# A change to a kernel

A Trainium2 kernel in Tile. Each change is traced through the code before it is run; then its result is given, and at the end why.

## The inputs

From the reference program:

~~~python
kernel_name = 'mk_adaln_d1_jaxref_r4_69b49a'
~~~

The reference program's inputs, by name, type and shape:

~~~text
L0_attn_out: float32 [4, 2048, 256]
L0_attn_Ww: float32 [256, 256]
L0_attn_Wr: float32 [256, 256]
L0_attn_decay: float32 [4]
L0_attn_log_alpha: float32 [4]
L0_ffn_w1_w: float32 [1024, 256]
L0_ffn_w1_s: float32 [1024]
L0_ffn_w2_w: float32 [1024, 256]
L0_ffn_w2_s: float32 [1024]
L0_ffn_h1_w: float32 [1024, 1024]
L0_ffn_h1_s: float32 [1024]
L0_ffn_h2_w: float32 [1024, 1024]
L0_ffn_h2_s: float32 [1024]
L0_ffn_w3_w: float32 [256, 1024]
L0_ffn_w3_s: float32 [256]
L0_c: float32 [4, 256]
L0_wmod: float32 [256, 1536]
~~~

## The kernel

This version passes the check below. Parts that the changes do not touch are left out, as marked.

~~~python
from contextlib import ExitStack, contextmanager
import numpy as np
import concourse.bass as bass
import concourse.tile as tile
from concourse import mybir
from concourse._compat import with_exitstack
F32 = mybir.dt.float32
FR = mybir.dt.float32r
BF = mybir.dt.bfloat16
U16 = mybir.dt.uint16
I32 = mybir.dt.int32
AF = mybir.ActivationFunctionType
ALU = mybir.AluOpType
AX = mybir.AxisListType
PSUM = bass.MemoryType.PSUM
DRAM = bass.MemoryType.DRAM
P = 128
C = 64
K = 32
IDENT = 0
KEPT = 128
DIFF, STRICT, PROW, TAIL = (KEPT + n for n in (0, 64, 128, 192))
NCONST = KEPT + 193
# ... lines 24 to 34 left out
def over(ap, dim, n):
    shape = list(ap.shape)
    shape.insert(dim, n)
    return ap.unsqueeze(dim).to_broadcast(shape)
class Engine:
    def __init__(self, eng):
        self.eng, self.last = eng, None
    def __getattr__(self, name):
        make = getattr(self.eng, name)
        def call(*args, **kwargs):
            made = make(*args, **kwargs)
            self.last = made.ins
            return made
        return call
@with_exitstack
def adaln_block_kernel(ctx: ExitStack, tc: tile.TileContext, x_in, ww, wr, decay, log_alpha, w1, w2, h1, h2, w3, scol,
                       s3, c_t, wmod, consts, out):
    nc = tc.nc
    B, T, D = x_in.shape
    H = decay.shape[0]
    HID = w1.shape[1]
    NK, NH = D // P, HID // P
    NS = T // C
    NP = NS // 2
    N = 2 * B * C
    EPS = 1e-5
# ... lines 61 to 63 left out
    def stage():
        with ExitStack() as stack:
            for e in engines:
                if e.last is not None:
                    stack.enter_context(tc.issue_after(e.last))
            yield
    cp = ctx.enter_context(tc.tile_pool(name="const", bufs=1))
    ps2 = ctx.enter_context(tc.tile_pool(name="ps2", bufs=2, space=PSUM))
    ps1 = ctx.enter_context(tc.tile_pool(name="ps1", bufs=1, space=PSUM))
    pf = ctx.enter_context(tc.tile_pool(name="pf", bufs=3, space=PSUM))
    dp = ctx.enter_context(tc.tile_pool(name="dram", bufs=1, space=DRAM))
    kept = cp.tile([P, KEPT], F32, name="kept")
    ident = kept[:, IDENT:IDENT + P]
    wwT = cp.tile([P, NK, D], F32, name="wwT")
    wrT = cp.tile([P, 2, NK, D], F32, name="wrT")
    sc = cp.tile([P, 4, NH], F32, name="sc")
    LT = cp.tile([P, 4, C], F32, name="LT")
    NLT = cp.tile([P, 4, C], F32, name="NLT")
    gpT = cp.tile([P, 2, C], F32, name="gpT")
    gtail = cp.tile([P, H], F32, name="gtail")
    gC = cp.tile([P, 2], F32, name="gC")
    mod = cp.tile([P, 6, 2, D], F32, name="mod")
    half = cp.tile([P, 8], F32, name="half")
    SA, CA, GA, SB, CB, GB = range(6)
    fw1 = cp.tile([P, NK, HID], FR, name="fw1")
    fw2 = cp.tile([P, NK, HID], FR, name="fw2")
    fw3 = cp.tile([P, NH, D], FR, name="fw3")
    flag = cp.tile([1, 1], I32, name="flag")
    ys = [cp.tile([P, 2, D], F32, name=f"y{n}") for n in range(6)]
    rks = [cp.tile([P, 2, D], F32, name=f"rk{n}") for n in range(2)]
    keys = [cp.tile([P, 2, 2, 2, C + 1], F32, name=f"keys{n}") for n in range(2)]
    vs = [cp.tile([P, 2, D], F32, name=f"v{n}") for n in range(2)]
    rkgs = [cp.tile([P, 2, 2, 2, C], F32, name=f"rkg{n}") for n in range(2)]
    xn0 = rkgs[0].rearrange("q p n b t -> q (p n b t)").rearrange("q (n d) -> q n d", n=2)
    wkgs = [cp.tile([P, 2, D], F32, name=f"wkg{n}") for n in range(2)]
    hid = cp.tile([P, 2, D], F32, name="hid")
    IT = cp.tile([P, 2, 8, C], F32, name="IT")
    E = cp.tile([P, 2, 8, C], F32, name="E")
    S = cp.tile([P, 2, 4, C], F32, name="S")
    U = cp.tile([P, K, K], F32, name="U")
    Z = cp.tile([P, 16, K], F32, name="Z")
    Dm = cp.tile([P, 2, 8, K], F32, name="Dm")
    firsts = xn0, Dm.rearrange("q s u i -> q (s u i)").rearrange("q (n d) -> q n d", n=2)
    d1 = dp.tile([4, 2, 8, K, K], F32, name="d1")
    d2 = dp.tile([K, 4, 2, 8, K], F32, name="d2")
    fhs = [dp.tile([NH, P, NH, P], F32, name=f"fh{n}") for n in range(2)]
# ... lines 110 to 113 left out
    ap = ctx.enter_context(tc.tile_pool(name="att", bufs=1))
    st = ctx.enter_context(tc.tile_pool(name="stats", bufs=2))
    def move(out, in_):
        sp.dma_start(out=out, in_=in_)
    def heads(t):
        return t.rearrange("q n (a d) -> q (n a) d", d=C)
    def load(s):
        for b in range(2):
            move(out=ys[s % 6][C * b:C * b + C], in_=x_in[b::2, s * C:(s + 1) * C, :].rearrange("q t d -> t q d"))
    def moments(s, tag="bs"):
        x = ys[s % 6]
        mv = st.tile([P, 2, 2], F32, tag="mv" + tag, name="mv", bufs=2)
        for n in range(2):
            bs = st.tile([P, 6], F32, tag="bs", name="bs")
            dve.bn_stats(bs, x[:, n, :])
            dve.bn_aggr(mv[:, n, :], bs)
        rs = st.tile([P, 2], F32, tag="rs" + tag, name="rs", bufs=2)
        dve.tensor_scalar(rs, mv[:, :, 1], EPS, None, ALU.add)
        pool.tensor_tensor(rs, rs, half[:, 0:2], ALU.pow)
        return mv, rs
    def modulated(to, s, got, shift, scale):
        x, (mv, rs) = ys[s % 6], got
        for n in range(2):
            dve.scalar_tensor_tensor(to[:, n, :], x[:, n, :], mv[:, n, 0:1], mod[:, scale, n, :], ALU.subtract, ALU.mult)
        for n in range(2):
            dve.scalar_tensor_tensor(to[:, n, :], to[:, n, :], rs[:, n:n + 1], mod[:, shift, n, :], ALU.mult, ALU.add)
    def local_hidden(s, hid, got):
        modulated(hid, s, got, SA, CA)
    def local_squares(hid):
        sq = ap.tile([P, 2, D], F32, tag="xn", name="sq")
        act.activation(sq, hid, AF.Square)
        return sq
    def local_sizes(sq):
        rn = st.tile([P, 8], F32, tag="rn", name="rn")
        dve.tensor_reduce(rn, heads(sq), AX.X, ALU.add)
        dve.tensor_scalar(rn, rn, 1e-24, None, ALU.max)
        pool.tensor_tensor(rn, rn, half, ALU.pow)
        return rn
    def local_units(s, hid, rn):
        pool.tensor_tensor(heads(rks[s % 2]), heads(hid), over(rn, 2, C), ALU.mult)
    def local_residual(s, hid):
        x = ys[s % 6]
        t = ap.tile([P, 2, D], F32, tag="tmp", name="gh")
        pool.tensor_tensor(t, hid, mod[:, GA], ALU.mult)
        pool.tensor_tensor(x, x, t, ALU.add)
    def local_keys(s, hid):
        key, rk = keys[s % 2], rks[s % 2]
        tp = ps2.tile([P, 2, 2, 2, P], F32, tag="a2", name="tp")
        for a, src in enumerate((hid, rk)):
            for p in range(2):
                for n in range(2):
                    pe.transpose(tp[:, a, p, n, :], src[:, n, p * P:(p + 1) * P], ident)
        k4, old = (t.rearrange("q p n b t -> q (p n b) t") for t in (key, keys[1 - s % 2]))
        if s > 0:
            act.copy(k4[:, :, 0:1], old[:, :, C:C + 1])
        act.copy(k4[:, :, 1:C + 1], tp[:, 1].rearrange("q p n (b t) -> q (p n b) t", t=C))
        hT = ap.tile([P, 2, 2, P], F32, tag="hT", name="hT")
        act.copy(hT[:, :, 0, :], tp[:, 0, :, 0, :])
        act.copy(hT[:, :, 1, :].rearrange("q p (b t) -> q p b t", t=C)[:, :, ::-1, :],
                 tp[:, 0, :, 1, :].rearrange("q p (b t) -> q p b t", t=C))
        return hT
    def local_reads(s):
        pool.tensor_tensor(rkgs[s % 2].rearrange("q p n b t -> q p (n b) t"),
                           keys[s % 2].rearrange("q p n b t -> q p (n b) t")[:, :, :, 1:C + 1], over(gpT, 2, 4), ALU.mult)
    def local_shift(s):
        rk, wkg = rks[s % 2], wkgs[s % 2]
        for b in range(2):
            if s > 0:
                move(out=wkg[C * b:C * b + 1], in_=rks[1 - s % 2][C * b + C - 1:C * b + C])
            move(out=wkg[C * b + 1:C * b + C], in_=rk[C * b:C * b + C - 1])
    def local_writes(s):
        w4 = wkgs[s % 2].rearrange("q n (a d) -> q n a d", d=C)
        pool.tensor_tensor(w4, w4, over(over(gtail, 1, 2), 3, C), ALU.mult)
    def local_values(s, hT):
        vp = ps1.tile([P, 2, D], F32, tag="a1", name="vp")
        for n in range(2):
            for k in range(NK):
                pe.matmul(vp[:, n, :], lhsT=hT[:, k, n, :], rhs=wwT[:, k, :], start=k == 0, stop=k == NK - 1)
        act.copy(vs[s % 2], vp)
    def local_grams(s, now=True):
        i, key = s % 2, keys[s % 2]
        G = ps2.tile([P, 2, 2, 256], F32, tag="a2", name="G")
        for p in range(2):
            for n in range(2):
                for h in range(2):
                    r = slice(C * h, C * h + C)
                    for b in range(2):
                        pe.matmul(G[C * b:C * b + C, h, p, n * (C + 1):(n + 1) * (C + 1)],
                                  lhsT=key[r, p, n, b, 0:C], rhs=key[r, p, n, b, :], start=True, stop=True)
        g4 = G.rearrange("q h p m -> q (h p) m")[:, :, 0:2 * (C + 1)].rearrange("q a (n t) -> q a n t", t=C + 1)
        def mask(m):
            to, at_, by = ((E, 0, NLT), (IT, 1, LT))[m]
            dve.tensor_tensor(to[:, i].rearrange("q (a n) t -> q a n t", n=2), g4[:, :, :, at_:at_ + C], over(by, 2, 2),
                              ALU.mult)
        if now:
            mask(0)
            mask(1)
        return mask
    def local_begin():
        for b in range(2):
            for k in range(2):
                r = slice(C * b + K * k, C * b + K * k + K)
                move(out=d1[2 * b + k].rearrange("s u j i -> j (s u) i"),
                     in_=E.rearrange("q s u i -> q (s u) i")[r, :, K * k:K * k + K])
        for g in range(2):
            move(out=U[C * g:C * g + C], in_=d1.rearrange("x s u j i -> (x s u) j i"))
        pool.memset(Z, 0.0)
        diag = Z.rearrange("q c i -> q (c i)")
        for g in range(2):
            pool.memset(diag[C * g:C * g + C, g::K + 2], 1.0)
    def local_inverse(j):
        n, w = j // 2 + 1, K - 1 - j
        t = ap.tile([P, 16, K], F32, tag="zt", name="zt")
        dve.tensor_tensor(t[:, 0:n, 0:w], Z[:, 0:n, j:j + 1].to_broadcast([P, n, w]), over(U[:, j, j + 1:K], 1, n),
                          ALU.mult)
        dve.tensor_tensor(Z[:, 0:n, j + 1:K], Z[:, 0:n, j + 1:K], t[:, 0:n, 0:w], ALU.add)
# ... lines 230 to 240 left out
    def local_diagonal():
        E4, D4 = (t.rearrange("q s (a n) i -> q (s a) n i", n=2) for t in (E, Dm))
        dve.transpose(D4[:, :, 0, :], E4[:, :, 0, 0:K])
        for b in range(2):
            dve.transpose(D4[C * b:C * b + K, :, 1, :], E4[C * (1 - b):C * (1 - b) + K, :, 1, 0:K])
    def local_merge1():
        yp = ps2.tile([P, 2, 512], F32, tag="a2", name="yp")
        for i in range(2):
            for u in range(8):
                for b in range(2):
                    a, e, n, m = C * b, C * (b ^ u % 2), u % 2, (4 * i + u // 2) * K
                    pe.matmul(yp[e + K:e + C, n, m:m + K], lhsT=E[a:a + K, i, u, K:C], rhs=Dm[a:a + K, i, u, :],
                              start=True, stop=True)
        Y = ap.tile([P, 2, 8, K], F32, tag="zt", name="Y")
        for b in range(2):
            r = slice(C * b + K, C * b + C)
            act.copy(Y.rearrange("q s (a n) i -> q n (s a) i", n=2)[r],
                     yp[r, :, 0:8 * K].rearrange("q n (a i) -> q n a i", i=K))
        return Y
    def local_merge2(Y):
        ep = ps1.tile([P, 2, 8, K], F32, tag="a1", name="ep")
        for i in range(2):
            for u in range(8):
                for b in range(2):
                    a = C * b
                    pe.matmul(ep[a:a + K, i, u, :], lhsT=Y[a + K:a + C, i, u, :], rhs=E[a + K:a + C, i, u, K:C],
                              start=True, stop=True)
        for b in range(2):
            r = slice(C * b, C * b + K)
            act.copy(E[r, :, :, K:C], ep[r])
    UNITS = [(p, n, h, b) for p in range(2) for n in range(2) for h in range(2) for b in range(2)]
    BY_NH = [(p, n, h, b) for p in range(2) for b in range(2) for n in range(2) for h in range(2)]
    BY_NB = [(p, n, h, b) for p in range(2) for h in range(2) for n in range(2) for b in (1, 0)]
    def at(p, h):
        return slice(P * p + C * h, P * p + C * h + C)
    def rec_state(s):
        key, rkg, v = keys[s % 2], rkgs[s % 2], vs[s % 2]
        R = ps2.tile([P, 2, 512], F32, tag="a2", name="R")
        O = ps2.tile([P, 2, 512], F32, tag="a2", name="O")
        for p, n, h, b in UNITS:
            r, m = slice(C * h, C * h + C), (2 * n + p) * C
            e = C * (b ^ n)
            pe.matmul(R[e:e + C, h, m:m + C], lhsT=key[r, p, n, b, 0:C], rhs=S[r, b, 2 * p + n, :], start=True, stop=True)
        for p, n, h, b in BY_NH:
            r, o, m = slice(C * h, C * h + C), C * (h ^ n), (2 * p + b) * C
            pe.matmul(O[o:o + C, n, m:m + C], lhsT=S[r, b, 2 * p + n, :], rhs=rkg[r, p, n, b, :], start=True, stop=True)
        by = "q n (p h e) -> q h (n p) e"
        dve.tensor_tensor(v.rearrange(by, p=2, h=2), v.rearrange(by, p=2, h=2),
                          R[:, :, 0:256].rearrange("q h (m e) -> q h m e", e=C), ALU.subtract)
        oT = ap.tile([P, 4, 2, C], F32, tag="oT", name="oT", bufs=2)
        act.copy(oT.rearrange("q (p n) b t -> q n p (b t)", n=2), O[:, :, 0:256].rearrange("q n (p c) -> q n p c", p=2))
        return oT
    def rec_values(s):
        v = vs[s % 2]
        V = ps2.tile([P, 2, 512], F32, tag="a2", name="V")
        for p, n, h, b in BY_NB:
            q, e, u = slice(C * b, C * b + C), C * (b ^ n), 4 * h + 2 * p + n
            pe.matmul(V[q, n, at(p, h)], lhsT=E[e:e + C, s % 2, u, :], rhs=v[e:e + C, n, at(p, h)], start=True, stop=True)
        vn = ap.tile([P, 2, D], F32, tag="vn", name="vn")
        act.copy(vn, V[:, :, 0:D])
        return vn
    def rec_update(s, vn, oT):
        wkg = wkgs[s % 2]
        new = ps2.tile([P, 2, 2, 256], F32, tag="a2", name="new")
        OI, SS = new[:, :, 0, :], new[:, :, 1, :]
        for p, n, h, b in UNITS:
            q, m = slice(C * b, C * b + C), (2 * p + n) * C
            pe.matmul(SS[C * h:C * h + C, b, m:m + C], lhsT=wkg[q, n, at(p, h)], rhs=vn[q, n, at(p, h)],
                      start=True, stop=True)
        for p, n, h, b in UNITS:
            q, o, u, m = slice(C * b, C * b + C), C * (h ^ n), 4 * h + 2 * p + n, (2 * p + n) * C
            pe.matmul(OI[o:o + C, b, m:m + C], lhsT=vn[q, n, at(p, h)], rhs=IT[q, s % 2, u, :], start=True, stop=True)
        for p in range(2):
            m = slice(2 * p, 2 * p + 2)
            dve.scalar_tensor_tensor(S[:, :, m, :].rearrange("q b m e -> q b (m e)"),
                                     S[:, :, m, :].rearrange("q b m e -> q b (m e)"), gC[:, p:p + 1],
                                     SS[:, :, p * P:(p + 1) * P], ALU.mult, ALU.add)
        new4 = OI.rearrange("q b (m t) -> q m b t", t=C)
        if oT is None:
            oT = ap.tile([P, 4, 2, C], F32, tag="oT", name="oT", bufs=2)
            dve.tensor_copy(oT, new4)
        else:
            dve.tensor_tensor(oT, new4, oT, ALU.add)
        return oT
    def rec_out(s, oT):
        ap_ = ps1.tile([P, 2, D], F32, tag="a1", name="ap_")
        for n in range(2):
            for p in range(2):
                pe.matmul(ap_[:, n, :], lhsT=oT[:, 2 * p + n].rearrange("q b t -> q (b t)"), rhs=wrT[:, n, p, :],
                          start=p == 0, stop=p == 1)
        return ap_
    def rec_gain(s, ap_, eng=pool):
        y = ys[s % 6]
        t = ap.tile([P, 2, D], F32, tag="ga", name="ga")
        dve.tensor_tensor(t, ap_, mod[:, GA], ALU.mult)
        eng.tensor_tensor(y, y, t, ALU.add)
    def split(to, a, eng=None):
        act.copy(to[0], a)
        (eng or dve).tensor_tensor(to[1], a, to[0].bitcast(F32), ALU.subtract)
    def ffn_norm(s, got, xn=None):
        xn = ap.tile([P, 2, D], F32, tag="xn", name="xn") if xn is None else xn
        modulated(xn, s, got, SB, CB)
        return xn
    def ffn_turn(s, xn, hs, exact):
        tp = ps1.tile([P, NK, 2, P], F32, tag="a1", name="tpf")
# ... lines 346 to 354 left out
    class Ffn:
        GATED, GELU, LAST = 16, 64, 8
        UNITS = GATED + GELU + LAST
        def __init__(self, g, hs, fp, exact):
            self.g, self.a, self.fp, self.exact = g, hs, fp, exact
            self.parts = 2 if exact else 1
            self.next, self.new, self.coming, self.todo, self.lower, self.at = None, [], [], None, [], 0
        def run(self):
            for n, _ in enumerate(self.fractions()):
                while self.lower and self.lower[0][0] <= n:
                    self.lower.pop(0)[1]()
                self.at = n + 1
                yield
        def fractions(self):
            for o in range(NH):
                yield from self.gated(o)
            for layer in range(2):
                for o in range(NH):
                    yield from self.hidden(layer, o)
            yield from self.last()
# ... lines 375 to 382 left out
        def boundary(self, n):
            left = -(n + 1 - self.GATED) % 32
            return 0.92 * left if n >= self.GATED - 4 and 0 < left < 4 else None
        def ring(self, k):
            return self.fp.tile([P, k, P], FR if self.exact else F32, tag="w", name="w", bufs=3)
        def fetch(self, src, o):
            t = self.ring(src.shape[0] // P)
            nc.sync.dma_start(out=t, in_=src[:, o:o + P].rearrange("(k p) o -> p k o", p=P))
            return t
        def acts(self, o):
            if o == 0:
                self.next = self.fp.tile([P, NH, self.parts, N], FR if self.exact else F32, tag="act", name="act")
            to = self.next[:, o, 0, :]
            if self.exact:
                to = self.fp.tile([P, N], F32, tag="raw", name="raw", bufs=4)
            return to
        def done(self, o, to, eng=dve, wait=0):
            if self.exact:
                high, low = (self.next[:, o, n, :] for n in range(2))
                act.copy(high, to)
                self.lower.append((self.at + wait, lambda: eng.tensor_tensor(low, to, high.bitcast(F32), ALU.subtract)))
            if o == NH - 1:
                self.a = self.next
        def product(self, ps, w, units):
            count = w.shape[1] * self.parts
            for m in range(count):
                k, i = divmod(m, self.parts)
                pe.matmul(ps, lhsT=w[:, k, :], rhs=self.a[:, k, i, :], start=m == 0, stop=m == count - 1)
                if (m + 1) * units % count == 0 and m < count - 1:
                    yield
        def gated(self, o):
            pair = []
            for w, src in ((fw1, w1), (fw2, w2)):
                ps = pf.tile([P, N], F32, tag="f", name="ps1")
# ... lines 417 to 427 left out
            if o == NH - 1:
                self.done(o, to, wait=2)
            if o > NH - 4:
                self.stream(o - NH + 3)
            yield
        def stream(self, m):
            if self.exact and m < 2 * NH:
                w = self.ring(NH)
                self.coming.append(w)
                act.dma_start(out=w.bitcast(F32), in_=fhs[m // NH][m % NH])
        def hidden(self, layer, o):
            ps = pf.tile([P, N], F32, tag="f", name="ps2")
            w = self.coming.pop(0) if self.exact else self.fetch((h1, h2)[layer], o * P)
            yield from self.product(ps, w, 4)
            to = self.acts(o)
            act.activation(to, ps, AF.Gelu, scale=sc[:, 2 + layer, o:o + 1])
            self.done(o, to, wait=2)
            self.stream(layer * NH + o + 3)
            yield
        def last(self):
            ps = [pf.tile([P, 2, D], F32, tag="f", name="ps3") for i in range(2)]
            most, count = (NH - 1) * self.parts, NH * self.parts
            def some(i, n, ms):
                at_ = slice((2 * i + n) * P, (2 * i + n + 1) * P)
                for d in (0,) if self.exact else range(0, D, P):
                    w = fw3 if self.exact else self.fetch(w3, d)
                    for m in ms if self.exact else range(count):
                        k, j = divmod(m, self.parts)
                        pe.matmul(ps[i][:, n, d:d + w.shape[2]], lhsT=self.a[:, k, j, at_], rhs=w[:, k, :],
                                  start=m == 0, stop=m == count - 1)
            for i in range(2):
                if self.exact:
                    some(i, 0, range(most))
                yield
                yield
            for i in range(2):
                some(i, 0, range(most, count))
                some(i, 1, range(count))
                t = ap.tile([P, 2, D], F32, tag="gb", name="gb")
                dve.tensor_tensor(t, ps[i], mod[:, GB], ALU.mult)
                self.new.append((2 * self.g + i, t))
                if self.g == NP - 1:
                    self.store(dve)
                yield
                yield
        def store(self, eng):
            s, t = self.new.pop(0)
            y = ys[s % 6]
            eng.tensor_tensor(y, y, t, ALU.add)
            for b in range(2):
                rows = out[b::2, s * C:(s + 1) * C, :].rearrange("q t d -> t q d")
                move(out=rows, in_=y[C * b:C * b + C])
    with tc.tile_pool(name="setup", bufs=1) as su:
        wmv = wmod.rearrange("(k p) o -> p k o", p=P)
        wm = [su.tile([P, NK, 2 * D], F32, name=f"wm{n}") for n in range(3)]
        act.dma_start(out=wm[0], in_=wmv[:, :, 0:2 * D])
        cT = su.tile([P, NK, B], F32, name="cT")
        move(out=cT, in_=c_t.rearrange("(k p) b -> p k b", p=P))
        dec = su.tile([P, 2, H], F32, name="dec")
        move(out=dec[:, 0, :], in_=decay.partition_broadcast(P))
        load(0)
        load(1)
        sk = su.tile([P, NCONST - KEPT], F32, name="sk")
        move(out=sk, in_=consts[:, KEPT:NCONST])
        move(out=kept, in_=consts[:, 0:KEPT])
        move(out=dec[:, 1, :], in_=log_alpha.partition_broadcast(P))
        move(out=wm[1], in_=wmv[:, :, 2 * D:4 * D])
        load(2)
        move(out=wwT, in_=ww.rearrange("(k p) o -> p k o", p=P))
        parts = [(t, w, k) for t, w in ((fw1, w1), (fw2, w2)) for k in range(NK)]
        parts += [(fw3, w3, k) for k in range(0, NH, 4)] + [(fhs[n], w, k) for n, w in enumerate((h1, h2)) for k in range(NH)]
        staged, seen, gone = [], [], []
        def fetch(count):
            for n in range(count):
                t = su.tile([P, HID], F32, tag="st", name="st", bufs=10)
                _, w, k = parts[len(staged)]
                staged.append(t)
                k2 = HID // w.shape[1]
                act.dma_start(out=t.rearrange("q (k o) -> q k o", k=k2),
                              in_=w[P * k:P * (k + k2), :].rearrange("(k p) o -> p k o", p=P))
        bad = pf.tile([1, 512], F32, tag="f", name="bad")
        ones = su.tile([P, 1], BF, name="ones")
        dve.memset(ones, 1.0)
        def look(count):
            for n in range(len(seen), len(seen) + count):
                seen.append(n)
                with stage():
                    low = su.tile([P, HID], BF, tag="low", name="low", bufs=2)
                    act.copy(low, staged[n].bitcast(U16).rearrange("q (o e) -> q o e", e=2)[:, :, 0])
                    for m in range(2):
                        pe.matmul(bad, lhsT=ones, rhs=low[:, 512 * m:512 * m + 512], start=n == 0 and m == 0,
                                  stop=n == len(parts) - 1 and m == 1)
        def keep(count):
            for n in range(count):
                at_ = 6 + len(gone)
                to, w, k = parts[at_]
                gone.append(at_)
                with stage():
                    act.dma_start(out=to[:, :, k, :].rearrange("o p c -> p o c"),
                                  in_=staged[at_].rearrange("q (o c) -> q o c", c=P))
        def bulk(count, more=1):
            for n in range(count):
                look(1)
                keep(1)
                with stage():
                    fetch(min(more, len(parts) - len(staged)))
        def part(at_, n):
            return sk[:, at_ - KEPT:at_ - KEPT + n]
        sg = su.tile([P, NK * B + H], F32, name="sg")
        gam = sg[:, NK * B:]
        act.activation(sg[:, 0:NK * B], cT.rearrange("q k b -> q (k b)"), AF.Sigmoid)
        act.activation(gam, dec[:, 0, :], AF.Sigmoid)
        scT = su.tile([P, NK, B], F32, name="scT")
        dve.tensor_tensor(scT.rearrange("q k b -> q (k b)"), cT.rearrange("q k b -> q (k b)"), sg[:, 0:NK * B], ALU.mult)
        scb = su.tile([P, NK, B, C], F32, name="scb")
        dve.tensor_copy(scb, over(scT, 3, C))
        with stage():
            fetch(8)
        lg = su.tile([P, H], F32, name="lg")
        with stage():
            act.activation(lg, gam, AF.Ln)
        def rows(n, k):
            return scb[:, k, 2 * n:2 * n + 2, :].rearrange("q b t -> q (b t)")
        def modulation(j):
            got = []
            for n in range(2):
                ps = pf.tile([P, 2, D], F32, tag="f", name="ps_mod")
                for k in range(NK):
                    pe.matmul(ps, lhsT=rows(n, k), rhs=wm[j][:, k, :], start=k == 0, stop=k == NK - 1)
                got.append(ps)
            return got
        with stage():
            got = [moments(0), moments(1)]
            for n, ps in enumerate(modulation(0)):
                dve.tensor_copy(mod[:, SA, n, :], ps[:, 0, :])
                dve.tensor_scalar(mod[:, CA, n, :], ps[:, 1, :], 1.0, None, ALU.add)
            lgc = su.tile([P, 2], F32, name="lgc")
# ... lines 565 to 575 left out
        hids = [su.tile([P, 2, D], F32, name=f"hid{n}") for n in range(3)] + [hid]
        def begin(s, got):
            local_hidden(s, hids[s], got)
            sq = ap.tile([P, 2, D], F32, tag="xn", name="sq")
            dve.tensor_tensor(sq, hids[s], hids[s], ALU.mult)
            return local_sizes(sq)
        with stage():
            rn = begin(0, got[0])
            local_units(0, hids[0], rn)
        with stage():
            rn = begin(1, got[1])
            local_units(1, hids[1], rn)
            dve.tensor_tensor(LT, LT, over(part(STRICT, C), 1, 4), ALU.mult)
            dve.tensor_scalar(NLT, LT, -1.0, None, ALU.mult)
        with stage():
            hT0 = local_keys(0, hids[0])
        with stage():
            local_values(0, hT0)
        with stage():
            hT1 = local_keys(1, hids[1])
            masks = [local_grams(0, False), local_grams(1, False)]
        with stage():
            masks[0](0)
            masks[1](0)
        with stage():
            local_begin()
            local_shift(0)
            local_shift(1)
            masks[0](1)
            masks[1](1)
            got = moments(2)
        with stage():
            local_values(1, hT1)
        look(8)
        with stage():
            rn = begin(2, got)
        with stage():
            for n in range(6):
                to, w, k = parts[n]
                k2 = HID // w.shape[1]
                dve.tensor_copy(to[:, k:k + k2, :].rearrange("q k o -> q (k o)"), staged[n])
            local_units(2, hids[2], rn)
        with stage():
            first = su.tile([K, K], F32, name="first")
            act.copy(first, U[P - K:P, 0, :])
            fetch(4)
            move(out=wm[2], in_=wmv[:, :, 4 * D:6 * D])
            load(3)
            move(out=wrT[:, 0], in_=wr.rearrange("(k p) o -> p k o", p=P))
            for h in range(2):
                move(out=wrT[C * (1 - h):C * (1 - h) + C, 1], in_=wr.rearrange("(k h p) o -> h p k o", h=2, p=C)[h])
            s3b = su.tile([P, D], F32, name="s3b")
            move(out=s3b, in_=s3.partition_broadcast(P))
            move(out=sc, in_=scol)
        for j in range(K - 1):
            with stage():
                local_inverse(j)
        alc = su.tile([P, 2, 2], F32, name="alc")
# ... lines 634 to 637 left out
                    act.copy(alc[r, n, :], dec[r, 1, :].rearrange("q (p h) -> q h p", h=2)[:, h ^ n, :])
            act.activation(alc, alc, AF.Exp)
        with stage():
            for n, ps in enumerate(modulation(1)):
                act.copy(mod[:, GA, n, :], ps[:, 0, :])
                act.copy(mod[:, SB, n, :], ps[:, 1, :])
        keep(2)
        with stage():
            hT = local_keys(2, hids[2])
        with stage():
            for n, ps in enumerate(modulation(2)):
                act.activation(mod[:, CB, n, :], ps[:, 0, :], AF.Identity, bias=1.0)
                act.copy(mod[:, GB, n, :], ps[:, 1, :])
        bulk(4, 0)
        def bounded(to):
            ab = su.tile([P, D], F32, tag="size", name="size", bufs=2)
            dve.scalar_tensor_tensor(ab, to, -1.0, to, ALU.mult, ALU.max)
            dve.tensor_scalar(ab, ab, 0.25, None, ALU.max)
            dve.tensor_scalar(to, to, 0.0, 2.0, ALU.is_ge, ALU.mult)
            dve.scalar_tensor_tensor(to, to, -1.0, ab, ALU.add, ALU.mult)
# ... lines 658 to 660 left out
        with stage():
            for n in range(2):
                bounded(mod[:, GA, n, :])
            local_writes(0)
            local_writes(1)
            local_reads(1)
        with stage():
            for n in range(2):
                bounded(mod[:, GB, n, :])
            dve.tensor_tensor(mod[:, GB], mod[:, GB], over(s3b, 1, 2), ALU.mult)
            local_residual(0, hids[0])
        with stage():
            got = moments(3)
            for p in range(2):
                for n in range(2):
                    dve.tensor_scalar(wrT[:, n, p, :], wrT[:, n, p, :], alc[:, n, p:p + 1], None, ALU.mult)
        with stage():
            local_diagonal()
            act.copy(first[:, 0:1], Dm[0:K, 1, 7, K - 1:K])
            fetch(6)
        with stage():
            Y = local_merge1()
        with stage():
            local_merge2(Y)
        bulk(1)
        with stage():
            vn = rec_values(0)
            rn = begin(3, got)
            local_residual(1, hids[1])
        bulk(1)
        with stage():
            oT = rec_update(0, vn, None)
            local_shift(2)
            local_units(3, hid, rn)
        with stage():
            oT1 = rec_state(1)
        bulk(1)
        with stage():
            vn = rec_values(1)
        with stage():
            a = rec_out(0, oT)
        with stage():
            rec_gain(0, a, dve)
        with stage():
            oT = rec_update(1, vn, oT1)
        bulk(1)
        with stage():
            got = moments(0)
            local_values(2, hT)
        with stage():
            hT = local_keys(3, hid)
        with stage():
            a = rec_out(1, oT)
        with stage():
            local_grams(2)
            local_shift(3)
        bulk(1)
        with stage():
            rec_gain(1, a, dve)
        with stage():
            ffn_norm(0, got, firsts[0])
        bulk(len(parts) - len(seen))
        with stage():
            got = moments(1)
            local_grams(3)
        with stage():
            ffn_norm(1, got, firsts[1])
            local_begin()
            local_residual(2, hids[2])
        with stage():
            local_values(3, hT)
            local_reads(3)
            local_writes(2)
            local_writes(3)
            local_residual(3, hid)
        some = su.tile([1, 1], F32, name="some")
        dve.tensor_reduce(some, bad, AX.X, ALU.add)
        dve.tensor_scalar(flag, some, 0.0, None, ALU.is_gt)
    val = nc.values_load(flag, min_val=0, max_val=1)
    COSTS = {"state": (1.05, 0.75, 0.6, (("a2", 2.6), ("a2", 2.6))), "merge1": (0.5, 0, 1.2, (("a2", 2.4),)),
             "merge2": (0.6, 0, 1.2, (("a1", 2.4),)), "V": (0.5, 0, 0.6, (("a2", 1.8),)),
             "update": (1.05, 1.7, 0, (("a2", 3.2),)), "out": (1.55, 0, 0, (("a1", 9.0),)), "gain": (0, 0.75, 0, ()),
             "fmom": (0, 1.3, 0, ()), "norm": (0, 2.0, 0, ()), "turn": (0.45, 0.75, 0.6, (("a1", 2.6),)),
             "mom": (0, 1.3, 0, ()), "hidden": (0, 2.0, 0, ()), "squares": (0, 0, 0.65, ()), "sizes": (0, 0.9, 0, ()),
             "keys": (0.85, 0, 1.7, (("a2", 2.9),)), "values": (1.55, 0, 0.6, (("a1", 2.5),)),
             "gram": (0.6, 1.4, 0, (("a2", 2.7),)), "row": (0, 0.55, 0, ()), "diag": (0, 1.3, 0, ())}
    class Beside:
        RANK = ("diag", "merge1", "merge2", "V", "update", "state1", "gram", "begin", "blocks", "keys", "gain", "out", "fmom",
                "norm", "turn", "units1", "row", "state0", "units0", "sizes", "squares", "shift", "reads", "values",
                "writes", "residual", "hidden", "mom", "load")
        SHARED = {"squares": "sizes", "norm": "turn"}
        APART = ("row", "mom", "hidden", "sizes")
        def __init__(self, exact, fp, done):
            self.exact, self.fp, self.hs, self.had = exact, fp, None, {}
            self.t, self.dve, self.act, self.limit, self.gated, self.taken, self.ahead = 0.0, 0.0, 0.0, None, False, False, False
            self.free = {"a1": [0.0], "a2": [0.0, 0.0]}
            self.done = dict.fromkeys(done, -20.0) | {("begin", 1): -4.0}
            self.todo = []
            for g in range(NP):
                self.pair(g)
            self.todo.sort(key=lambda e: self.RANK.index(f"{e[0][0]}{e[0][1] % 2}" if e[0][0] in ("state", "units") else e[0][0]))
        def add(self, kind, s, what, args, after, to=None):
            if (kind, s) not in self.done:
                self.todo.append(((kind, s), what, args, after, to))
        def step(self, s):
            oT = f"oT{s % 2}"
            self.add("state", s, rec_state, (s,), [("update", s - 1, 2.8), ("out", s - 2, 0), ("reads", s, 2.5)], oT)
            self.add("V", s, rec_values, (s,), [("merge2", s // 2, 4.2), ("state", s, 3.6), ("values", s, 3.5)], "vn")
            self.add("update", s, rec_update, (s, "vn", oT), [("V", s, 2.2), ("writes", s, 2.0)], oT)
            self.add("out", s, rec_out, (s, oT), [("update", s, 4.0), ("gain", s - 1, 0)], "ap")
            self.add("gain", s, rec_gain, (s, "ap"), [("out", s, 1.9), ("residual", s, 3.5)])
            self.add("fmom", s, lambda s: moments(s, "f"), (s,), [("gain", s, 3.0), ("norm", s - 2, 0)], f"fmv{s % 2}")
            self.add("norm", s, ffn_norm, (s, f"fmv{s % 2}"), [("fmom", s, 2.8), ("turn", s - 1, 0)], "xn")
            self.add("turn", s, self.turn, (s, "xn"), [("norm", s, 2.6)] + ([("gated", s // 2 - 1, 0)] if s > 1 else []))
        def local(self, s):
            g = s // 2
            self.add("load", s, load, (s,), [("store", s - 6, 0)] if s > 5 else [])
            self.add("mom", s, moments, (s,), [("load", s, 6.0), ("hidden", s - 1, 0)], "mv")
            self.add("hidden", s, local_hidden, (s, hid, "mv"),
                     [("mom", s, 2.8), ("keys", s - 1, 0), ("residual", s - 1, 1.5)])
            self.add("squares", s, local_squares, (hid,), [("hidden", s, 2.4), ("sizes", s - 1, 0)], "sq")
            self.add("sizes", s, local_sizes, ("sq",), [("squares", s, 1.2)], "rn")
            self.add("units", s, local_units, (s, hid, "rn"), [("sizes", s, 1.5), ("shift", s - 1, 0), ("keys", s - 2, 0)])
            self.add("residual", s, local_residual, (s, hid), [("units", s, 0)])
            self.add("keys", s, local_keys, (s, hid), [("units", s, 4.0), ("values", s - 1, 0), ("gram", s - 2, 0),
                                                       ("state", s - 2, 0), ("reads", s - 2, 0)], "hT")
            self.add("reads", s, local_reads, (s,), [("keys", s, 2.0), ("state", s - 2, 0)])
            self.add("values", s, local_values, (s, "hT"), [("keys", s, 2.4), ("V", s - 2, 0)])
            self.add("shift", s, local_shift, (s,), [("units", s, 3.0), ("update", s - 2, 0)])
            self.add("writes", s, local_writes, (s,), [("shift", s, 4.5)])
            self.add("gram", s, local_grams, (s,), [("keys", s, 2.8), ("V", g * 2 - 1, 0), ("update", g * 2 - 1, 0)])
        def pair(self, g):
            a, b = 2 * g, 2 * g + 1
            if g > 0:
                self.add("diag", g, local_diagonal, (), [("blocks", g, 10.0)])
                self.add("merge1", g, local_merge1, (), [("diag", g, 2.2)], "Y")
                self.add("merge2", g, local_merge2, ("Y",), [("merge1", g, 3.2)])
            self.step(a)
            self.step(b)
            self.local(a)
            self.local(b)
            if g > 0:
                self.add("begin", g, local_begin, (), [("gram", a, 0), ("gram", b, 0)])
                for j in range(K - 1):
                    self.add("row", (g, j), local_inverse, (j,), [("row", (g, j - 1), 0) if j else ("begin", g, 11.0)])
                self.add("blocks", g, local_blocks, (), [("row", (g, K - 2), 1.0)])
        def turn(self, s, xn):
            if s % 2 == 0:
                self.hs = self.fp.tile([P, NK, 2 if self.exact else 1, N], FR if self.exact else F32, tag="hs",
                                       name="hs", bufs=1)
            ffn_turn(s, xn, self.hs, self.exact)
        def ready(self, key, after):
            if key[0] in self.SHARED and self.taken:
                return None
            if any((k, s) not in self.done for k, s, _ in after):
# ... lines 816 to 820 left out
            for on, busy in ((on_dve, self.dve), (on_act, self.act)):
                if on:
                    t = max(t, busy - on_pe - 0.7)
                    if self.limit is not None and max(self.t + on_pe, busy) + on > self.limit:
                        t = max(t, self.limit)
            tiles = [k for k, _ in tiles]
            for k in set(tiles):
                t = max(t, sorted(self.free[k])[tiles.count(k) - 1])
            return t
        def hinders(self, n, soon):
            key = self.todo[n][0]
            kept = self.t, self.dve, self.act, {k: list(v) for k, v in self.free.items()}
            self.takes(key)
            self.t = kept[0]
            late = any(m < n and kept[0] < r < kept[0] + 4 and self.todo[m][0][0] not in self.APART
                       and (self.ready(self.todo[m][0], self.todo[m][3]) or 0) > r + 0.1 for r, m in soon)
            self.t, self.dve, self.act, self.free = kept
            return late
        def takes(self, key):
# ... lines 840 to 842 left out
            for k, time in tiles:
                self.free[k].sort()
                self.free[k][0] = max(start + time, self.dve + 0.3 if on_dve else 0, self.act + 0.3 if on_act else 0)
            if key[0] == "gain":
                self.free["a1"] = [self.dve + 0.3]
        def issue(self, e):
            key, what, args, _, to = e
            self.todo.remove(e)
            with stage():
                got = what(*(self.had[a] if isinstance(a, str) else a for a in args))
            if to:
                self.had[to] = got
            if key[0] in self.SHARED:
                self.taken = True
            if key[0] in self.SHARED.values():
                self.taken = False
            self.done[key] = self.t
            self.takes(key)
        def run(self, until=None):
            while True:
                soon = [(r, n) for n, e in enumerate(self.todo) if (r := self.ready(e[0], e[3])) is not None]
                now = next((n for r, n in soon if r <= self.t and not self.hinders(n, soon)), None)
                if now is not None:
                    self.issue(self.todo[now])
                elif until and until not in self.done:
                    self.t = max(self.t + 0.2, min(soon)[0])
                else:
                    return
        def passed(self, on_pe, on_dve, on_act):
            self.t += on_pe
            if on_dve:
                self.dve = max(self.dve, self.t) + on_dve
            if on_act:
                self.act = max(self.act, self.t) + on_act
    SET_UP = [(kind, s) for s in range(4) for kind in (
        "load", "mom", "hidden", "squares", "sizes", "units", "residual", "keys", "values", "shift", "writes", "gram")]
    SET_UP += [(kind, s) for s in range(2) for kind in ("state", "V", "update", "out", "gain", "fmom", "norm", "turn")]
    SET_UP += [("reads", s) for s in (0, 1, 3)] + [("merge2", 0), ("begin", 1)]
    def steps(exact):
        for e in engines:
            e.last = None
        with tc.tile_pool(name="ffn", bufs=2) as fp:
            beside = Beside(exact, fp, SET_UP)
            for s in range(2):
                with stage():
                    beside.turn(s, firsts[s])
            f = None
            for g in range(NP):
                beside.run(("turn", 2 * g + 1))
                beside.t = max(beside.t, beside.done["turn", 2 * g + 1] + 2.2)
                before, f = f, Ffn(g, beside.hs, fp, exact)
                run, n = f.run(), 0
                while True:
                    with stage():
                        if next(run, run) is run:
                            break
                    beside.passed(*f.cost(n))
                    left, beside.gated = f.boundary(n), n < Ffn.GATED - 1
                    beside.ahead = g > 1
                    beside.limit = None if left is None else beside.t + left
                    if before and n == Ffn.GATED + 1:
                        with stage():
                            before.store(pool)
                        beside.done["store", 2 * g - 1] = beside.t
                    if g < NP - 1 and n == Ffn.UNITS - 3:
                        with stage():
                            f.store(pool)
                        beside.done["store", 2 * g] = beside.t
                    if n == Ffn.GATED - 1:
                        beside.done["gated", g] = beside.t
                    beside.run()
                    n += 1
            assert not beside.todo, beside.todo
    with tc.If(val == 0) as cmp:
        steps(True)
    with cmp.Else():
        steps(False)
def kernel(**inputs):
    import concourse.bacc as _bacc
    from concourse.bass_utils import run_bass_kernel_spmd as _run
    g = {k: np.asarray(v) for k, v in inputs.items()}
    scales = np.stack([g[f"L0_ffn_{k}_s"].reshape(-1, P) for k in ("w1", "w2", "h1", "h2")])
    given = {
        "x": g["L0_attn_out"], "ww": g["L0_attn_Ww"].T, "wr": g["L0_attn_Wr"].T, "decay": g["L0_attn_decay"],
        "log_alpha": g["L0_attn_log_alpha"], "w1": g["L0_ffn_w1_w"].T, "w2": g["L0_ffn_w2_w"].T,
        "h1": g["L0_ffn_h1_w"].T, "h2": g["L0_ffn_h2_w"].T, "w3": g["L0_ffn_w3_w"].T,
        "scol": scales.transpose(2, 0, 1), "s3": g["L0_ffn_w3_s"], "c_t": g["L0_c"].T, "wmod": g["L0_wmod"],
        "consts": constants(),
    }
    nc = _bacc.Bacc("TRN2", target_bir_lowering=False, num_devices=1)
    arrays, args = {}, []
    for name, a in given.items():
        a = np.ascontiguousarray(a)
        arrays[f"in_{name}_dram"] = a
        args.append(nc.dram_tensor(f"in_{name}_dram", a.shape, mybir.dt.from_np(a.dtype), kind="ExternalInput").ap())
    shape = g["L0_attn_out"].shape
    args.append(nc.dram_tensor("out_0_dram", shape, F32, kind="ExternalOutput").ap())
# ... lines 940 to 944 left out
~~~

## The check

Each version is built for the chip and then run in the instruction-level simulator with its race detector on. The run must end, and the outputs must be finite and agree with the reference within bounds. A version can fail by a data race, a semaphore race, a deadlock, NaN or inf, wrong values, a read of memory that it has not written, or a refusal by the build. The simulator fills memory that was never written with NaN and refuses most reads of bytes that still belong to an earlier tile. Tile gives a tile its slot at its first write; tiles of one tag take their slots in the order in which the code first writes them, while other ready work may be reordered; a deadlock over slots is found when the kernel is built.

## Change 1, to the kernel above

~~~diff
--- before.py
+++ after.py
@@ -491,15 +491,14 @@
         move(out=sk, in_=consts[:, KEPT:NCONST])
         move(out=kept, in_=consts[:, 0:KEPT])
         move(out=dec[:, 1, :], in_=log_alpha.partition_broadcast(P))
-        move(out=wm[1], in_=wmv[:, :, 2 * D:4 * D])
         load(2)
         move(out=wwT, in_=ww.rearrange("(k p) o -> p k o", p=P))
         parts = [(t, w, k) for t, w in ((fw1, w1), (fw2, w2)) for k in range(NK)]
         parts += [(fw3, w3, k) for k in range(0, NH, 4)] + [(fhs[n], w, k) for n, w in enumerate((h1, h2)) for k in range(NH)]
-        staged, seen, gone = [], [], []
+        staged, seen, known, gone = [], [], [], []
         def fetch(count):
             for n in range(count):
-                t = su.tile([P, HID], F32, tag="st", name="st", bufs=10)
+                t = su.tile([P, HID], F32, tag="st", name="st", bufs=14)
                 _, w, k = parts[len(staged)]
                 staged.append(t)
                 k2 = HID // w.shape[1]
@@ -510,12 +509,19 @@
         dve.memset(ones, 1.0)
         def look(count):
             for n in range(len(seen), len(seen) + count):
-                seen.append(n)
                 with stage():
-                    low = su.tile([P, HID], BF, tag="low", name="low", bufs=2)
+                    low = su.tile([P, HID], BF, tag="low", name="low", bufs=3)
                     act.copy(low, staged[n].bitcast(U16).rearrange("q (o e) -> q o e", e=2)[:, :, 0])
+                seen.append(low)
+                if len(seen) - len(known) == 3:
+                    counted()
+        def counted():
+            while len(known) < len(seen):
+                n = len(known)
+                known.append(n)
+                with stage():
                     for m in range(2):
-                        pe.matmul(bad, lhsT=ones, rhs=low[:, 512 * m:512 * m + 512], start=n == 0 and m == 0,
+                        pe.matmul(bad, lhsT=ones, rhs=seen[n][:, 512 * m:512 * m + 512], start=n == 0 and m == 0,
                                   stop=n == len(parts) - 1 and m == 1)
         def keep(count):
             for n in range(count):
@@ -525,12 +531,6 @@
                 with stage():
                     act.dma_start(out=to[:, :, k, :].rearrange("o p c -> p o c"),
                                   in_=staged[at_].rearrange("q (o c) -> q o c", c=P))
-        def bulk(count, more=1):
-            for n in range(count):
-                look(1)
-                keep(1)
-                with stage():
-                    fetch(min(more, len(parts) - len(staged)))
         def part(at_, n):
             return sk[:, at_ - KEPT:at_ - KEPT + n]
         sg = su.tile([P, NK * B + H], F32, name="sg")
@@ -542,7 +542,7 @@
         scb = su.tile([P, NK, B, C], F32, name="scb")
         dve.tensor_copy(scb, over(scT, 3, C))
         with stage():
-            fetch(8)
+            fetch(12)
         lg = su.tile([P, H], F32, name="lg")
         with stage():
             act.activation(lg, gam, AF.Ln)
@@ -587,6 +587,7 @@
             local_units(1, hids[1], rn)
             dve.tensor_tensor(LT, LT, over(part(STRICT, C), 1, 4), ALU.mult)
             dve.tensor_scalar(NLT, LT, -1.0, None, ALU.mult)
+        look(2)
         with stage():
             hT0 = local_keys(0, hids[0])
         with stage():
@@ -606,7 +607,8 @@
             got = moments(2)
         with stage():
             local_values(1, hT1)
-        look(8)
+        look(10)
+        counted()
         with stage():
             rn = begin(2, got)
         with stage():
@@ -619,6 +621,7 @@
             first = su.tile([K, K], F32, name="first")
             act.copy(first, U[P - K:P, 0, :])
             fetch(4)
+            move(out=wm[1], in_=wmv[:, :, 2 * D:4 * D])
             move(out=wm[2], in_=wmv[:, :, 4 * D:6 * D])
             load(3)
             move(out=wrT[:, 0], in_=wr.rearrange("(k p) o -> p k o", p=P))
@@ -641,14 +644,15 @@
             for n, ps in enumerate(modulation(1)):
                 act.copy(mod[:, GA, n, :], ps[:, 0, :])
                 act.copy(mod[:, SB, n, :], ps[:, 1, :])
-        keep(2)
+        keep(6)
         with stage():
             hT = local_keys(2, hids[2])
         with stage():
             for n, ps in enumerate(modulation(2)):
                 act.activation(mod[:, CB, n, :], ps[:, 0, :], AF.Identity, bias=1.0)
                 act.copy(mod[:, GB, n, :], ps[:, 1, :])
-        bulk(4, 0)
+        look(4)
+        counted()
         def bounded(to):
             ab = su.tile([P, D], F32, tag="size", name="size", bufs=2)
             dve.scalar_tensor_tensor(ab, to, -1.0, to, ALU.mult, ALU.max)
@@ -678,64 +682,64 @@
             local_diagonal()
             act.copy(first[:, 0:1], Dm[0:K, 1, 7, K - 1:K])
             fetch(6)
+        keep(2)
         with stage():
             Y = local_merge1()
+            local_residual(1, hids[1])
         with stage():
             local_merge2(Y)
-        bulk(1)
         with stage():
             vn = rec_values(0)
             rn = begin(3, got)
-            local_residual(1, hids[1])
-        bulk(1)
         with stage():
             oT = rec_update(0, vn, None)
             local_shift(2)
             local_units(3, hid, rn)
+            local_residual(2, hids[2])
+        look(2)
         with stage():
             oT1 = rec_state(1)
-        bulk(1)
         with stage():
             vn = rec_values(1)
         with stage():
             a = rec_out(0, oT)
+        look(1)
         with stage():
             rec_gain(0, a, dve)
         with stage():
             oT = rec_update(1, vn, oT1)
-        bulk(1)
         with stage():
             got = moments(0)
+            a = rec_out(1, oT)
+            local_shift(3)
+        look(1)
+        with stage():
             local_values(2, hT)
         with stage():
             hT = local_keys(3, hid)
         with stage():
-            a = rec_out(1, oT)
-        with stage():
-            local_grams(2)
-            local_shift(3)
-        bulk(1)
+            masks = [local_grams(2, False), local_grams(3, False)]
+            ffn_norm(0, got, firsts[0])
         with stage():
             rec_gain(1, a, dve)
-        with stage():
-            ffn_norm(0, got, firsts[0])
-        bulk(len(parts) - len(seen))
+        look(2)
+        counted()
+        some = su.tile([1, 1], F32, name="some")
         with stage():
             got = moments(1)
-            local_grams(3)
+        with stage():
+            for m in range(2):
+                masks[0](m)
         with stage():
             ffn_norm(1, got, firsts[1])
+        with stage():
+            dve.tensor_reduce(some, bad, AX.X, ALU.add)
+            dve.tensor_scalar(flag, some, 0.0, None, ALU.is_gt)
+        with stage():
+            for m in range(2):
+                masks[1](m)
             local_begin()
-            local_residual(2, hids[2])
-        with stage():
             local_values(3, hT)
-            local_reads(3)
-            local_writes(2)
-            local_writes(3)
-            local_residual(3, hid)
-        some = su.tile([1, 1], F32, name="some")
-        dve.tensor_reduce(some, bad, AX.X, ALU.add)
-        dve.tensor_scalar(flag, some, 0.0, None, ALU.is_gt)
     val = nc.values_load(flag, min_val=0, max_val=1)
     COSTS = {"state": (1.05, 0.75, 0.6, (("a2", 2.6), ("a2", 2.6))), "merge1": (0.5, 0, 1.2, (("a2", 2.4),)),
              "merge2": (0.6, 0, 1.2, (("a1", 2.4),)), "V": (0.5, 0, 0.6, (("a2", 1.8),)),
@@ -754,7 +758,7 @@
             self.exact, self.fp, self.hs, self.had = exact, fp, None, {}
             self.t, self.dve, self.act, self.limit, self.gated, self.taken, self.ahead = 0.0, 0.0, 0.0, None, False, False, False
             self.free = {"a1": [0.0], "a2": [0.0, 0.0]}
-            self.done = dict.fromkeys(done, -20.0) | {("begin", 1): -4.0}
+            self.done = dict.fromkeys(done, -20.0) | {("begin", 1): -2.0}
             self.todo = []
             for g in range(NP):
                 self.pair(g)
@@ -875,9 +879,11 @@
             if on_act:
                 self.act = max(self.act, self.t) + on_act
     SET_UP = [(kind, s) for s in range(4) for kind in (
-        "load", "mom", "hidden", "squares", "sizes", "units", "residual", "keys", "values", "shift", "writes", "gram")]
-    SET_UP += [(kind, s) for s in range(2) for kind in ("state", "V", "update", "out", "gain", "fmom", "norm", "turn")]
-    SET_UP += [("reads", s) for s in (0, 1, 3)] + [("merge2", 0), ("begin", 1)]
+        "load", "mom", "hidden", "squares", "sizes", "units", "keys", "values", "shift", "gram")]
+    SET_UP += [("residual", s) for s in range(3)]
+    SET_UP += [(kind, s) for s in range(2) for kind in ("reads", "writes", "state", "V", "update", "out", "gain", "fmom",
+                                                        "norm", "turn")]
+    SET_UP += [("merge2", 0), ("begin", 1)]
     def steps(exact):
         for e in engines:
             e.last = None
~~~

### Trace

1. Hunks in order.
 - The load of `wm[1]` leaves the early loads; a `known` list appears; tag "st" goes from `bufs=10` to 14.
 - `look` now fills `low` (bufs 2 to 3), and `counted` issues the `bad` matmuls.
 - `bulk`, which looked, kept and fetched, is removed.
 - `fetch(8)` becomes `fetch(12)`. `look(2)` is added before `local_keys(0)`. `look(8)` becomes `look(10)` plus `counted()`.
 - `wm[1]` is loaded after `fetch(4)`.
 - `keep(2)` becomes `keep(6)`, and `bulk(4, 0)` becomes `look(4)` plus `counted()`.
 - The tail is rearranged: one `keep(2)` after `fetch(6)`, scattered looks, `residual` moved, `rec_out(1)` before `local_values(2)`, both grams open in "a2", and the flag computed before `local_begin`.
 - The `begin` time changes, and `SET_UP` drops residual 3, reads 3 and writes 2 and 3.

2. Sizes. `low[:, 512 * m:512 * m + 512]` with m in 0..1 gives HID = 1024, so NH = 8. Two transposed halves give NK = 2, D = 256, and B = 4. `parts` then has 4 entries for fw1 and fw2 (0..3), 2 for fw3 (4, 5), 8 for h1 into `fhs[0]` (6..13) and 8 for h2 into `fhs[1]` (14..21). The total is 22.

3. Space. The setup pool in bytes:
 - wm 12288, st 14 x 4096 = 57344, low 6144, hids 6144.
 - scb 2048, size 2048, s3b 1024, sk 800, first 128.
 - About ten tiles of 32 to 64 bytes, near 320.

 The sum is about 88288. The pool "ffn", opened after it closes over the same const, att and stats pools, holds at least act 65536, raw 8192, w 12288 and hs 8192 = 94208, and it fits in the passing code. The setup is about 5.9 KB below that. Tiles in the omitted setup lines are not counted; nothing printed suggests that they reach that size.

4. Do the "st" slots deadlock? Tiles 0..11 take slots 0..11. `fetch(4)` makes tiles 12..15; 14 and 15 need slots 0 and 1, whose readers (`look`, then `dve.tensor_copy(to[...], staged[n])` for n < 6) are traced before it. `fetch(6)` makes 16..21 over tiles 2..7. Tiles 2..5 are read out by the same copies, and 6 and 7 by `keep(6)` (at_ = 6..11). All readers precede, so no cycle forms.

5. The "low" ring. `look(2)` leaves two open. `look(10)` makes the third and calls `counted`, and at 12 tiles four groups of three are closed. `look(4)` closes three, and `counted()` closes the single one, giving 16. Then 2+1 closes three at 19, and 1+2 closes three at 22. Never more than three are open, matching bufs=3. `start` falls on n = 0, m = 0 and `stop` on n = 21, m = 1, so the bank's accumulation begins with a cleared region, as the Trainium skill's PSUM page requires of a group's first matmul.

6. The "a1" slot: `rec_out(1)` writes `ap_`, then `local_values(2)` wants the single slot, while the reader `rec_gain(1, a, dve)` is traced later. Does that close a loop? `rec_gain` runs on DVE behind `ffn_norm(0)`, which needs `moments(0)` and `mod`, nothing from `local_values(2)`. `stage` adds `issue_after` per engine only, so DVE can reach the gain while PE waits. No cycle.

7. The two open grams. `local_keys(3)` takes one "a2" slot and its act copies free it. G2 and G3 then hold both slots until `masks[0]` and `masks[1]`. No other "a2" tile is requested before them. It holds.

8. `ffn_norm(0)` writes `firsts[0]`, which is `rkgs[0]`. `local_reads(2)` writes that buffer and is now left to `Beside`, after `beside.turn(0, firsts[0])` has read it. Residual 2 needs `hids[2]` and the bounded GA, both earlier. Residual 3, reads 2 and 3, and writes 2 and 3 are absent from `SET_UP`, so `add` queues them. `wm[1]` is loaded before `modulation(1)`. These agree.

9. Now the waits and work that left with `bulk`: each trip called `look(1)`, `keep(1)` and `fetch`. Looks after the change: 2+10+4+2+1+1+2 = 22, complete. Fetches: 12+4+6 = 22, complete. Keeps before the change: `keep(2)`, `bulk(4, 0)`, five `bulk(1)`, then `bulk(22 - 17)`: 2+4+5+5 = 16, exactly parts 6..21. Keeps after it: `keep(6)` and `keep(2)`, 8 in all.

10. Which parts are those? `at_ = 6 + len(gone)` runs 6..11 for the first call and 12, 13 for the second. Part 13 is (`fhs[0]`, h1, k = 7). Parts 14..21, the eight rows of h2 bound for `fhs[1]`, are staged and looked at but never kept. Could an omitted line keep them? The passing code already kept all 16; one more keep would index `parts[22]`, so no hidden call exists, and the diff adds none beyond the `keep(2)`.

11. Who else writes `fhs[1]`? It comes from `dp.tile([NH, P, NH, P], F32, name=f"fh{n}")`, and only `keep`, through `to[:, :, k, :]`, writes it. The fw1, fw2 and fw3 copies cover n < 6 only.

12. Who reads it? `stream(m)`: `act.dma_start(out=w.bitcast(F32), in_=fhs[m // NH][m % NH])` for m < 16 when exact. `gated` issues m = 0..2 and `hidden(0, o)` issues m = o + 3, so m = 8 comes at layer 0, o = 5, the first read of `fhs[1][0]`. The last, m = 15, comes at layer 1, o = 4. `stream` is unchanged, and no alternative source for h2 exists on the exact path; the other path's `fetch((h1, h2)[layer], ...)` reads h2 itself.

13. Consequence. On the exact path (`val == 0`) the second hidden layer's weights are read from DRAM that nothing wrote. The simulator holds NaN there. The read itself is the first event. A build-time objection to a tile with no write is possible too, but it would concern the same unwritten read.

14. Weighing. Slots, PSUM banks and space close on printed lines. The missing eight keeps are certain on every schedule of the exact branch, and the exact branch is traced in the build regardless. The forecast is a read of memory never written, in `stream` at m = 8. NaN is the alternative name for the same fault.

Verdict before the run: it reads memory that it has not written, or goes out of bounds (chance of passing: 4 in 100).

### Result

The version produced NaN or inf.

~~~text
NonfiniteError: fh1_110 has 131072 nan elements, 100%
~~~

## Trying a fix

Steps 9 to 13 found this fault. `fh1_110` belongs to `fhs[1]`, and 131072 is P * NH * P, the one slab that `stream` reads at m = 8. The repair must keep parts 14 to 21, after `fetch(6)` has staged them and before the setup pool closes.

~~~diff
--- before.py
+++ after.py
@@ -725,4 +725,5 @@
         look(2)
         counted()
+        keep(8)
         some = su.tile([1, 1], F32, name="some")
         with stage():
~~~

`keep(8)` raises the count from 8 to 16, so `at_` runs 14 to 21 and fills every row of `fhs[1]`. All 22 tiles are staged by then, and no later `fetch` reuses a slot. No space is added. The copies only read tiles that `look` also reads. What remains is a second fault that the NaN hid, in the rearranged tail or in the work handed to `Beside`; its printed order looks sound. Chance of passing: 85 in 100.

The patched version passed the check.

The run confirms that writing `fhs[1]` suffices, and that the rearranged tail holds in the simulator; the patched version was not run on a chip. It cures the fault.

"The repair must keep parts 14 to 21" is too strong: copying `h2` straight into `fhs[1]` would also fill it. "after `fetch(6)` has staged them" holds only for parts 16 to 21: parts 14 and 15 are staged by `fetch(4)`. The eight copies now stand together at the setup's end; `keep(10)` in place of the `keep(2)` after `fetch(6)` is another place.

## Why change 1 failed

A DRAM tile holds only what some instruction writes into it, and staging or looking at a part writes nothing there. That follows from the code and the stated NaN fill.

Before the change, `bulk` protected these rows by pairing each `look(1)` with a `keep(1)`, and `bulk(len(parts) - len(seen))` ran the pair to the end of `parts`.

A chip would be harmed too (not run): with no instruction bringing h2 into `fhs[1]`, the second hidden layer would multiply by whatever DRAM held.

The trace in hindsight. The forecast named the right fault; the check reported it as NaN, which step 14 ranked second, as "the alternative name for the same fault". Steps 9 to 12 decided it, and they recount.

Step 8 errs in "is now left to `Beside`" for reads 2: the old `SET_UP` listed reads for 0, 1 and 3, so reads 2 was already left there.

Step 3 rested on left-out setup lines, so step 14 goes too far in saying that space closes "on printed lines"; the build accepted the space. It also accepted the unwritten tile, which settles step 13's possible objection. The patched version's pass bears out the counts of "low", "st" and PSUM slots.

To carry over. When a change removes a helper that did several jobs per call, count each job's calls before and after against the list it walks; here looks and fetches still reached 22, while keeps fell from 16 to 8 and left one DRAM buffer unwritten.
